# A change to a kernel

A Trainium2 kernel in raw Bass. Each change is traced through the code before it is run; then its result is given, and at the end why.

## The inputs

From the reference program:

~~~python
kernel_name = 'mk_prb_d1_jaxref_r8_4c99b2'
~~~

The reference program's inputs, by name, type and shape:

~~~text
L0_attn_x: float32 [8, 512, 128]
L0_attn_ln_w: float32 [128]
L0_attn_ln_b: float32 [128]
L0_attn_uv_w: float32 [640, 128]
L0_attn_uv_b: float32 [640]
L0_attn_gamma: float32 [2, 128]
L0_attn_beta: float32 [2, 128]
L0_attn_w: float32 [127]
L0_attn_o_w: float32 [128, 256]
L0_attn_o_b: float32 [128]
L0_ffn_W_router: float32 [128, 8]
L0_ffn_W_up: float32 [8, 128, 512]
L0_ffn_W_down: float32 [8, 512, 128]
L0_ffn_W_sh_up: float32 [128, 512]
L0_ffn_W_sh_down: float32 [512, 128]
~~~

## The kernel

This version passes the check below. Parts that the changes do not touch are left out, as marked.

~~~python
from contextlib import ExitStack
import numpy as np
import concourse.bass as bass
from concourse import mybir
from concourse.bass import ds
F32 = mybir.dt.float32
F32R = mybir.dt.float32r
I32 = mybir.dt.int32
ALU = mybir.AluOpType
ACT = mybir.ActivationFunctionType
AX = mybir.AxisListType
P = 128
B, T, D = 8, 512, 128
NT = B * T // P
TB = T // P
EU = 256
S = 128
HALF = S // 2
NE, H, TOPK = 8, 512, 2
HC = H // P
WREL = 127
EPS = 1e-5
START = 1
ROUNDS = 1 + 2 * NE * H // 1024
SLOT_TILES = TOPK * NT + NE
TOKEN, FIRST, ROW_W = D, D + 1, D + 2
SPARE = 1 + TOPK * NT * P
RESULT_ROWS = SPARE + SLOT_TILES * P + NT * P
# ... lines 29 to 35 stand in the diff
def shape_constants():
    c = np.zeros((P, C_W), np.float32)
# ... lines 38 to 45 stand in the diff
    angle = (np.arange(T, dtype=np.float32)[None, :] * inv[:, None]).astype(np.float64)
    c[:, C_COS:C_COS + T] = np.concatenate([np.cos(angle), np.cos(angle)])
    c[:, C_SIN:C_SIN + T] = np.concatenate([-np.sin(angle), np.sin(angle)])
    return c
def build(nc, x, ln_w, ln_b, uv_w, uv_b, gamma, beta, w, o_w, o_b,
          w_router, w_up, w_down, w_sh_up, w_sh_down, consts, out):
    x_v = x.rearrange("b (t p) d -> p (b t) d", p=P)
    out_v = out.rearrange("b (t p) d -> p (b t) d", p=P)
    slots_in = nc.dram_tensor("slots_in", (SLOT_TILES * P, ROW_W), F32).ap()
    results = nc.dram_tensor("results", (RESULT_ROWS, D), F32).ap()
    by_distance = nc.dram_tensor("by_distance", (1, 2 * T), F32).ap()
    slots_in_v = slots_in.rearrange("(s p) d -> p s d", p=P)
    results_v = results[1:SPARE].rearrange("(k n p) d -> p k n d", k=TOPK, p=P)
    with ExitStack() as ctx:
# ... lines 60 to 63 left out
        def sem(name):
            return ctx.enter_context(nc.semaphore(name))
        uvw_hi, uvw_lo = sb("uvw_hi", [P, UVC], F32R), sb("uvw_lo", [P, UVC], F32R)
        ow_hi, ow_lo = sb("ow_hi", [P, 2 * D], F32R), sb("ow_lo", [P, 2 * D], F32R)
# ... lines 68 to 71 left out
        x_all = sb("x_all", [P, NT, D])
        xs2, xs1, spare = sb("xs2", [P, TB, D]), sb("xs1", [P, TB, ROW_W]), sb("spare", [P, TB, D])
# ... lines 74 to 81 left out
        bias_t = sb("bias_t", [P, BIAS_W])
        cst = sb("cst", [P, C_COS])
        ident, below = cst[:, C_ID:C_ID + P], cst[:, C_LT:C_LT + P]
        ones = sb("ones", [P, P])
        zeros = spare[:, :, :].rearrange("p t d -> p (t d)")[:, 0:ROW_W]
        w_sb = sb("w_sb", [1, WREL])
        work = sb("work", [P, 8192])
        def cut(at, shape):
            n = int(np.prod(shape))
            v = work[:, at:at + n]
            names = "abcd"[:len(shape)]
            return v.rearrange(f"p ({' '.join(names)}) -> p {' '.join(names)}", **dict(zip(names, shape)))
        stage = cut(0, (2, 1024))
        uv_raw, ow_raw = cut(4096, (5, P)), cut(4096 + 640, (2, P))
# ... lines 96 to 105 stand in the diff
        ut = cut(1024, (2, T))
        vf = cut(2048, (TB, EU))
        rot1, rot2 = cut(3072, (2, T)), cut(4096, (2, T))
        kern = cut(5120, (2, T))
        sh = cut(6144, (2, T))
        out_t = cut(7168, (T,))
        sq = cut(7680, (T,)), spare[:, :, :].rearrange("p t d -> p (t d)")
        hid = cut(0, (2, H))
        slot_x = cut(1024, (2, 2, ROW_W))
# ... lines 115 to 119 left out
        neg_mean, minus_half = sb("neg_mean", [P, NT]), sb("minus_half", [P, NT])
        inv1, var2, inv2 = sb("inv1", [P, NT]), sb("var2", [P, NT]), sb("inv2", [P, NT])
        lnw_c, lnb_c, ob_c = sb("lnw_c", [P, 1]), sb("lnb_c", [P, 1]), sb("ob_c", [P, 1])
        uvb_c, uvbias = sb("uvb_c", [P, 4]), sb("uvbias", [P, 4])
        vb_bc = sb("vb_bc", [P, EU])
        gam, gam_sw = sb("gam", [P, 2]), sb("gam_sw", [P, 2])
        bet, bet_sw = sb("bet", [P, 2]), sb("bet_sw", [P, 2])
        wr = sb("wr", [P, NE])
        probs = sb("probs", [P, NT, NE])
        denom = sb("denom", [P, NT])
        weight = sb("weight", [P, TOPK, NT])
# ... lines 131 to 134 left out
        first_e = sb("first_e", [P, NT])
# ... lines 136 to 141 left out
        banks = [bank(f"bank{i}") for i in range(8)]
        ld = {n: sem(f"ld_{n}") for n in
              ("cst", "cols", "wide", "cos_sin", "uv", "ow", "x0", "x1", "x2", "x3", "w", "dist", "bias")}
        ld_w = [sem(f"ld_w{i}") for i in range(ROUNDS)]
        zero_filled, tokens_sent = sem("zero_filled"), sem("tokens_sent")
        zeros_set = sem("zeros_set")
        pads_set, dist_made, bias_turned = sem("pads_set"), sem("dist_made"), sem("bias_turned")
        bias_kept = sem("bias_kept")
        uv_turned, uv_copied, uv_bias_mm = sem("uv_turned"), sem("uv_copied"), sem("uv_bias_mm")
# ... lines 151 to 158 stand in the diff
        xs2_made, xs1_made, slots_now_made = sem("xs2_made"), sem("xs1_made"), sem("slots_now_made")
        ring_ready = sem("ring_ready")
        x2_hi_made, x2_lo_made, x1_hi_made, x1_lo_made = sem("x2_hi_made"), sem("x2_lo_made"), sem("x1_hi_made"), sem("x1_lo_made")
        silu_b_made, ut_made, v_biased, v_hi_made, v_lo_made = (
            sem("silu_b_made"), sem("ut_made"), sem("v_biased"), sem("v_hi_made"), sem("v_lo_made"))
        rot1_made, rot2_made, rot_sum, qk_made, qk_hi_made, qk_lo_made = (
            sem("rot1_made"), sem("rot2_made"), sem("rot_sum"), sem("qk_made"), sem("qk_hi_made"), sem("qk_lo_made"))
        kern_biased, kern_made, k_hi_made, k_lo_made, av_done = (
            sem("kern_biased"), sem("kern_made"), sem("k_hi_made"), sem("k_lo_made"), sem("av_done"))
        g_made, g_hi_made, g_lo_made = sem("g_made"), sem("g_hi_made"), sem("g_lo_made")
        sh_relu, sh_sq, sh_hi_made, sh_lo_made, shdn_done = (
            sem("sh_relu"), sem("sh_sq"), sem("sh_hi_made"), sem("sh_lo_made"), sem("shdn_done"))
        out_acc, out_t_made, out_turned, rows_added, mixed = (
            sem("out_acc"), sem("out_t_made"), sem("out_turned"), sem("rows_added"), sem("mixed"))
        ld_slots = [sem("ld_slots0"), sem("ld_slots1")]
        dest_parts, dest_made, returning = sem("dest_parts"), sem("dest_made"), sem("returning")
        returned = [sem(f"returned{i}") for i in range(4)]
        sx_turned, sx_hi_made, sx_lo_made, up_done, relu_done, hid_made, hid_turned, hid_hi_made, hid_lo_made, dn_done, y_made = (
            sem("sx_turned"), sem("sx_hi_made"), sem("sx_lo_made"), sem("up_done"), sem("relu_done"), sem("hid_made"),
            sem("hid_turned"), sem("hid_hi_made"), sem("hid_lo_made"), sem("dn_done"), sem("y_made"))
        sending = sem("sending")
        fetched = [sem(f"fetched{i}") for i in range(4)]
        half_sum, added, sum_made, stored = sem("half_sum"), sem("added"), sem("sum_made"), sem("stored")
# ... lines 182 to 189 left out
        RING = ["x2", "x1", "base", "bsw", "v0", "v1", "sh0", "sh1", "u0", "u1", "qk0", "qk1", "qk2", "qk3", "sh2", "sh3"]
# ... lines 191 to 223 left out
            for k in range(SLOT_TILES, STEPS):
                step(Tile(0, k), k % 4, load(Tile(0, k)) if load else None)
        @block.sync
        def _(sp):
            sp.dma_start(uv_raw, uv_w.rearrange("(c p) h -> p c h", p=P)).then_inc(ld["uv"], 16)
            sp.dma_start(ow_raw, o_w.rearrange("p (c e) -> p c e", c=2)).then_inc(ld["ow"], 16)
            for c in range(4):
                n = NT // 4
                sp.dma_start(x_all[:, c * n:(c + 1) * n, :], x_v[:, c * n:(c + 1) * n, :]).then_inc(ld[f"x{c}"], 16)
# ... lines 233 to 240 stand in the diff
                dst, e = stage[:, r % 2, :], (r - 1) % 4 * 2
                if r <= 4:
                    sp.dma_start(dst.rearrange("p (e h) -> p e h", e=2),
                                 w_up[e:e + 2].rearrange("e d h -> d e h")).then_inc(ld_w[r], 16)
                else:
                    sp.dma_start(dst.rearrange("p (e c d) -> p e c d", e=2, c=HC),
                                 w_down[e:e + 2].rearrange("e (c p) d -> p e c d", p=P)).then_inc(ld_w[r], 16)
            sp.wait_ge(tokens_sent, 16 * TOPK * NT)
            sp.wait_ge(mixed, START + B)
            n_pairs = SLOT_TILES // 4
            def load_group(at, h):
                sp.dma_start(slot_x[:, h], slots_in_v[:, at, :]).then_inc(ld_slots[h], 16)
            for h in range(2):
                load_group(slice(2 * h, 2 * h + 2), h)
            with sp.Fori(0, n_pairs - 1) as i:
                for h in range(2):
                    sp.wait_ge(sx_turned, i * 4 + (2 * h + 2))
                    sp.wait_ge(dest_made, i * 4 + (2 * h + 2))
                    load_group(ds(i * 4 + (2 * h + 4), 2), h)
            for r in range(4):
                sp.wait_ge(returned[r], 16 * n_pairs)
            n = NT // 4
            for c in range(4):
                for k in range(TOPK):
                    sp.dma_start(picked[:, c, k], results_v[:, k, c * n:(c + 1) * n, :]).then_inc(fetched[c], 16)
            for c in range(4):
                sp.wait_ge(sum_made, c + 1)
                sp.dma_start(out_v[:, c * n:(c + 1) * n, :], x_all[:, c * n:(c + 1) * n, :]).then_inc(stored, 16)
# ... lines 269 to 280 stand in the diff
            cols(lnw_c[:, :], ln_w.rearrange(as_col, a=1))
            cols(lnb_c[:, :], ln_b.rearrange(as_col, a=1))
            cols(ob_c[:, :], o_b.rearrange(as_col, a=1))
            cols(uvb_c[:, 0:2], uv_b[0:EU].rearrange("(a p) -> p a", p=P))
            cols(uvb_c[:, 2:3], uv_b[2 * EU:2 * EU + S].rearrange(as_col, a=1))
            cols(uvb_c[0:HALF, 3:4], uv_b[2 * EU + HALF:2 * EU + S].rearrange(as_col, a=1))
            cols(uvb_c[HALF:S, 3:4], uv_b[2 * EU:2 * EU + HALF].rearrange(as_col, a=1))
            for dst, dst_sw, src in ((gam, gam_sw, gamma), (bet, bet_sw, beta)):
                cols(dst[:, :], src.rearrange("a s -> s a"))
# ... lines 290 to 312 stand in the diff
            def of_ring(name, b):
                act.wait_ge(ring_ready, START + b * NRING + (RING.index(name) + 1))
                return ring(name)[:, :]
            def rows_hi(b):
                act.copy(x2_hi[:, :], of_ring("x2", b)).then_inc(x2_hi_made, 1)
                act.copy(x1_hi[:, :], of_ring("x1", b)).then_inc(x1_hi_made, 1)
            def base_silu(b):
                act.wait_ge(rot_sum, START + b)
                act.wait_ge(rot2_made, START + b)
                for n, name in enumerate(("base", "bsw")):
                    act.activation(silu_b[:, n, :], of_ring(name, b), ACT.Silu, bias=uvbias[:, 2 + n:3 + n])\
                       .then_inc(silu_b_made, 1)
            def v_silu(b):
                for n in range(2):
                    act.wait_ge(v_biased, START + b * 2 + (n + 1))
                    act.wait_ge(av_done, START + b * TB)
# ... lines 329 to 331 left out
            def u_silu(b):
                act.wait_ge(g_lo_made, START + b * 2)
                for n in range(2):
                    act.activation(ut[:, n, :], of_ring(f"u{n}", b), ACT.Silu, bias=uvbias[:, n:n + 1])\
                       .then_inc(ut_made, 1)
            def shared_relu(b, c):
                product = of_ring(f"sh{c}", b)
                act.wait_ge(sh_sq, START + b * HC + (c - 1) if c >= 2 else START + b * HC)
                act.wait_ge(sh_hi_made, START + b * HC + (c - 1) if c >= 2 else START + b * HC)
                act.activation(sh[:, c % 2, :], product, ACT.Relu).then_inc(sh_relu, 1)
            def shared_hi(b, c):
                act.wait_ge(sh_relu, START + b * HC + (c + 1))
                act.wait_ge(shdn_done, START + b * HC + (c - 1) if c >= 2 else START + b * HC)
                act.activation(sh_hi[:, c % 2, :], sh[:, c % 2, :], ACT.Square).then_inc(sh_hi_made, 1)
            def kernel_hi(b, j):
                act.wait_ge(kern_made, b * TB + (j + 1))
                act.wait_ge(av_done, START + b * TB + (j - 1) if j >= 2 else START + b * TB)
                act.copy(k_hi[:, j % 2, :], kern[:, j % 2, :]).then_inc(k_hi_made, 1)
            def gated_hi(b):
                for n in range(2):
                    act.wait_ge(g_made, START + b * 2 + (n + 1))
                    act.wait_ge(out_acc, START + b)
                    act.copy(g_hi[:, n, :], ut[:, n, :]).then_inc(g_hi_made, 1)
            def output_out(b):
                act.wait_ge(out_acc, START + b + 1)
                act.wait_ge(out_turned, START + b)
                act.activation(out_t, P_OUT[:, :], ACT.Identity, bias=ob_c[:, :]).then_inc(out_t_made, 1)
# ... lines 359 to 389 left out
            act.wait_ge(mixed, START + B)
            def step(s, j, _):
                if s.exists():
# ... lines 393 to 395 left out
                    act.copy(x1_hi[:, j % 2 * P:j % 2 * P + P], P_SX[j % 2][:, 0:P]).then_inc(sx_hi_made, 1)
                n, h = s.back(LAG_HT), (j - LAG_HT) % 2
                if n.exists():
# ... lines 399 to 401 left out
                    act.copy(sh_hi[:, h, :], P_HT[h][:, :]).then_inc(hid_hi_made, 1)
                n, h = s.back(LAG_UP), (j - LAG_UP) % 2
                if n.exists():
                    act.wait_ge(up_done, n.plus(1))
                    if n.is_at_least(2):
                        act.wait_ge(hid_turned, n.plus(-1))
                    act.activation(hid[:, h, :], P_UP[h][:, :], ACT.Relu).then_inc(relu_done, 1)
                    act.wait_ge(relu_done, n.plus(1))
                    act.activation(hid[:, h, :], hid[:, h, :], ACT.Square).then_inc(hid_made, 1)
# ... lines 411 to 417 stand in the diff
                count[chain.name] = count.get(chain.name, 0) + 1
                ins.then_inc(chain, 1)
                dve.wait_ge(chain, count[chain.name])
            dve.memset(zeros, 0.0).then_inc(zeros_set, 1)
# ... lines 422 to 427 stand in the diff
                with dve.Fori(0, n // 4) as i:
                    for k in range(4):
                        at = ds(i * 4 + (c * n + k), 1)
                        dve.bn_stats(st[:, at, :].rearrange("p a s -> p (a s)"),
                                     x_all[:, at, :].rearrange("p a d -> p (a d)")).then_inc(stat_chain, 1)
            dve.wait_ge(stat_chain, NT)
            count[stat_chain.name] = NT
            dve.tensor_tensor(mean_s[:, :], st[:, :, 1], st[:, :, 4], ALU.add)
            dve.tensor_tensor(mean_d[:, :], st[:, :, 1], st[:, :, 4], ALU.subtract)
            link(stat_chain, dve.tensor_tensor(var_s[:, :], st[:, :, 2], st[:, :, 5], ALU.add))
            dve.tensor_scalar(neg_mean[:, :], mean_s[:, :], -0.5, None, ALU.mult)
            dve.tensor_scalar(var_s[:, :], var_s[:, :], 1.0 / D, None, ALU.mult)
            link(stat_chain, dve.tensor_tensor(mean_d[:, :], mean_d[:, :], mean_d[:, :], ALU.mult))
            link(stat_chain, dve.scalar_tensor_tensor(var_s[:, :], mean_d[:, :], 0.25, var_s[:, :], ALU.mult, ALU.add))
            dve.tensor_scalar(inv1[:, :], var_s[:, :], EPS, None, ALU.add).then_inc(var_made, 1)
            dve.wait_ge(inv1_made, 1)
# ... lines 444 to 477 stand in the diff
                dve.tensor_scalar(rot_b[:, n, :], cos_sin[:, 1, :], gam_sw[:, n:n + 1], None, ALU.mult)
                link(prep_chain, dve.tensor_scalar(rot_d[:, n, :], cos_sin[:, 0, :], bet[:, n:n + 1], None, ALU.mult))
# ... lines 480 to 519 stand in the diff
                src, dst, by = sums[:, n % 2], sums[:, (n + 1) % 2], 1 << n
                link(route_chain, dve.tensor_tensor(dst[:, 16:16 + NT, :], src[:, 16:16 + NT, :],
                                                    src[:, 16 - by:16 - by + NT, :], ALU.add))
            run = sums[:, 1]
            link(route_chain, dve.tensor_scalar(tiles_i[:, :], run[:, 15 + NT, :], float(P - 1), None, ALU.add))
            link(route_chain, dve.tensor_scalar(tiles_n[:, :], tiles_i[:, :], 7, None, ALU.logical_shift_right))
            link(route_chain, dve.tensor_copy(ends[:, 0, 4:], tiles_n[:, :]))
            for n in range(3):
                src, dst, by = ends[:, n % 2], ends[:, (n + 1) % 2], 1 << n
                link(route_chain, dve.tensor_tensor(dst[:, 4:], src[:, 4:], src[:, 4 - by:4 - by + NE], ALU.add))
            link(route_chain, dve.tensor_scalar(starts[:, :], ends[:, 1, 3:3 + NE], float(P), None, ALU.mult))
            link(route_chain, dve.tensor_tensor(place, run[:, 15:15 + NT, :],
                                                starts[:, :].unsqueeze(1).broadcast_to([P, NT, NE]), ALU.add))
            link(route_chain, dve.tensor_tensor(place.rearrange(flat), banks[0][:, 0:NT * NE],
                                                place.rearrange(flat), ALU.add))
            for k, which in enumerate((first, second)):
# ... lines 536 to 544 stand in the diff
                ends[:, 0, 4:].unsqueeze(1).broadcast_to([P, SLOT_TILES, NE]), ALU.is_ge))
            link(route_chain, dve.tensor_reduce(owner_f[:, :], after, AX.X, ALU.add))
# ... lines 547 to 557 stand in the diff
                    last = dve.tensor_scalar(rows[:, t, 0:D], x_all[:, at, :].rearrange("p a d -> p (a d)"),
                                             neg_mean[:, at], inv[:, at], ALU.add, ALU.mult)
                return last
            def second_norm(b, first=False):
                if not first:
                    dve.wait_ge(ring_ready, START + b * NRING - (NRING - 1))
                normalized(xs2, inv2, b).then_inc(xs2_made, 1)
            def first_norm(b, first=False):
                if not first:
                    dve.wait_ge(ring_ready, START + b * NRING - (NRING - 2))
                    dve.wait_ge(tokens_sent, b * (16 * TOPK * TB))
# ... lines 569 to 572 left out
                normalized(xs1, inv1, b).then_inc(xs1_made, 1)
                dve.tensor_copy(slot_now[:, :, :], slot_i[:, :, ds(b * TB, TB)]).then_inc(slots_now_made, 1)
            def rows_lo(b):
                dve.wait_ge(x2_hi_made, b + 1)
                dve.tensor_tensor(x2_lo[:, :], ring("x2")[:, :], x2_hi[:, :].bitcast(F32), ALU.subtract).then_inc(x2_lo_made, 1)
                dve.wait_ge(x1_hi_made, b + 1)
                dve.tensor_tensor(x1_lo[:, :], ring("x1")[:, :], x1_hi[:, :].bitcast(F32), ALU.subtract).then_inc(x1_lo_made, 1)
            def rotate_base(b):
                dve.wait_ge(silu_b_made, START + b * 2 + 1)
                dve.wait_ge(qk_lo_made, START + b)
                dve.tensor_tensor(rot1, silu_b[:, 0:1, :].broadcast_to([P, 2, T]), rot_a[:, :, :], ALU.mult)\
                   .then_inc(rot1_made, 1)
            def rotate_sum(b):
                dve.wait_ge(rot1_made, b + 1)
                dve.wait_ge(rot2_made, START + b + 1)
                dve.tensor_tensor(rot1, rot1, rot2, ALU.add).then_inc(rot_sum, 1)
                dve.wait_ge(rot_sum, START + b + 1)
                dve.tensor_tensor(rot1, rot1, rot_d[:, :, :], ALU.add).then_inc(qk_made, 1)
            def qk_split(b):
                dve.wait_ge(qk_hi_made, b + 1)
                dve.wait_ge(qk_made, b + 1)
                dve.tensor_tensor(qk_lo[:, :, :], rot1, qk_hi[:, :, :].bitcast(F32), ALU.subtract).then_inc(qk_lo_made, 1)
            def v_bias(b):
                dve.wait_ge(v_lo_made, START + b * 2)
                for n in range(2):
                    dve.wait_ge(ring_ready, START + b * NRING + (RING.index(f"v{n}") + 1))
                    dve.tensor_tensor(vf[:, 2 * n:2 * n + 2, :], ring(f"v{n}")[:, :].rearrange("p (t e) -> p t e", t=2),
                                      vb_bc[:, :].unsqueeze(1).broadcast_to([P, 2, EU]), ALU.add).then_inc(v_biased, 1)
            def shared_lo(b, c):
                dve.wait_ge(sh_hi_made, START + b * HC + (c + 1))
                dve.wait_ge(sh_sq, START + b * HC + (c + 1))
                dve.tensor_tensor(sh_lo[:, c % 2, :], sq[c % 2], sh_hi[:, c % 2, :].bitcast(F32), ALU.subtract)\
                   .then_inc(sh_lo_made, 1)
            def kernel_square(b, j):
                dve.wait_ge(ring_ready, START + b * NRING + (RING.index(f"qk{j}") + 1))
                if j >= 2:
                    dve.wait_ge(k_lo_made, b * TB + (j - 1))
                at = (TB - 1 - j) * P
                dve.scalar_tensor_tensor(kern[:, j % 2, :], ring(f"qk{j}")[:, :], float(S) ** -0.5,
                                         bias_t[:, at:at + T], ALU.mult, ALU.add).then_inc(kern_biased, 1)
                dve.wait_ge(kern_biased, START + b * TB + (j + 1))
                dve.scalar_tensor_tensor(kern[:, j % 2, :], kern[:, j % 2, :], 0.0, kern[:, j % 2, :],
                                         ALU.max, ALU.mult).then_inc(kern_made, 1)
            def kernel_lo(b, j):
                dve.wait_ge(k_hi_made, b * TB + (j + 1))
                dve.wait_ge(kern_made, b * TB + (j + 1))
                dve.tensor_tensor(k_lo[:, j % 2, :], kern[:, j % 2, :], k_hi[:, j % 2, :].bitcast(F32), ALU.subtract)\
                   .then_inc(k_lo_made, 1)
            def gate(b):
                for n in range(2):
                    dve.wait_ge(av_done, START + b * TB + TB)
                    dve.wait_ge(ut_made, START + b * 2 + (n + 1))
                    dve.tensor_tensor(ut[:, n, :], P_AV[n][:, :], ut[:, n, :], ALU.mult).then_inc(g_made, 1)
            def gated_lo(b):
                for n in range(2):
                    dve.wait_ge(g_hi_made, b * 2 + (n + 1))
                    dve.wait_ge(g_made, START + b * 2 + (n + 1))
                    dve.tensor_tensor(g_lo[:, n, :], ut[:, n, :], g_hi[:, n, :].bitcast(F32), ALU.subtract)\
                       .then_inc(g_lo_made, 1)
            def mix(b):
                dve.wait_ge(out_turned, START + b + 1)
                dve.wait_ge(rows_added, b + 1)
                rows = x_all[:, ds(b * TB, TB), :]
                dve.tensor_tensor(rows, P_FIN[:, :].rearrange("p (t d) -> p t d", t=TB), rows, ALU.add).then_inc(mixed, 1)
# ... lines 637 to 674 left out
            def step(s, j, _):
# ... lines 676 to 689 left out
                if s.exists():
                    dve.wait_ge(sx_hi_made, s.plus(1))
                    at = j % 2 * P
# ... lines 693 to 708 left out
            for c in range(4):
                dve.wait_ge(fetched[c], TOPK * 16)
                for k in range(TOPK):
                    with dve.Fori(0, n // 4) as i:
                        for t in range(4):
                            at = ds(i * 4 + (c * n + t), 1)
                            rows = x_all[:, at, :].rearrange("p a d -> p (a d)")
# ... lines 716 to 723 left out
        def _(pool):
            for s in (rot2_made, v_lo_made, sh_sq):
                pool.sem_inc(s, START)
            pool.wait_ge(pads_set, 1)
            pool.wait_ge(var_made, 1)
            pool.tensor_tensor(inv1[:, :], inv1[:, :], minus_half[:, :], ALU.pow).then_inc(inv1_made, 1)
            pool.wait_ge(var2_made, 1)
            pool.tensor_tensor(inv2[:, :], inv2[:, :], minus_half[:, :], ALU.pow).then_inc(inv2_made, 1)
            for r in range(ROUNDS):
                for k in range(2):
                    pool.wait_ge(w_hi_made, 2 * r + k + 1)
                    pool.tensor_tensor(part_of("lo", r, k), stage[:, r % 2, k * H:(k + 1) * H],
                                       part_of("hi", r, k).bitcast(F32), ALU.subtract).then_inc(w_lo_made, 1)
            pool.wait_ge(w_lo_made, 2 * ROUNDS)
            pool.wait_ge(routed, 1)
            def rotate_swapped(b):
                pool.wait_ge(silu_b_made, START + b * 2 + 2)
                pool.wait_ge(rot_sum, START + b)
# ... lines 742 to 744 left out
            def send(t):
                for k in range(TOPK):
                    pool.indirect_dma_start(slots_in, bass.IndirectOffsetOnAxis(slot_now[:, k, t:t + 1], 0),
                                            xs1[:, t, :], None).then_inc(tokens_sent, 16)
            def v_split(b, n):
                pool.wait_ge(v_hi_made, b * 2 + (n + 1))
                pool.wait_ge(av_done, START + b * TB)
# ... lines 752 to 755 left out
            def shared_square(b, c):
                pool.wait_ge(sh_relu, START + b * HC + (c + 1))
                pool.wait_ge(sh_lo_made, START + b * HC + (c - 1) if c >= 2 else START + b * HC)
                pool.tensor_tensor(sq[c % 2], sh[:, c % 2, :], sh[:, c % 2, :], ALU.mult).then_inc(sh_sq, 1)
            def add_rows(b):
                rows = x_all[:, ds(b * TB, TB), :]
                pool.wait_ge(xs1_made, b + 1)
                pool.tensor_tensor(rows, rows, xs1[:, :, 0:D], ALU.add).then_inc(rows_added, 1)
            def turn(b, first, last):
                pool.wait_ge(slots_now_made, b + 1)
                pool.wait_ge(xs1_made, b + 1)
                pool.sem_inc(sending, 1)
# ... lines 768 to 780 left out
            pool.wait_ge(zero_filled, 16)
# ... lines 782 to 784 left out
            def step(s, j, _):
                n, k = s.back(LAG_BACK), (j - LAG_BACK) % 4
                if n.exists():
                    pool.wait_ge(y_made, n.plus(1))
                    pool.sem_inc(returning, 1)
# ... lines 790 to 792 left out
        @block.tensor
        def _(pe):
            for s in (logits_made, rx_turned, shdn_done, av_done, out_acc, out_turned, ring_ready):
                pe.sem_inc(s, START)
            def product(dst, w_hi, w_lo, m_hi, m_lo, start=True, stop=True):
                pe.matmul(dst, w_hi, m_lo, start=start, stop=False)
                pe.matmul(dst, w_lo, m_hi, start=False, stop=False)
                return pe.matmul(dst, w_hi, m_hi, start=False, stop=stop)
            pe.wait_ge(ld["cst"], 16)
# ... lines 802 to 834 stand in the diff
            pe.matmul(banks[1][:, 0:NT * NE], ones[:, :], picks, start=True, stop=True).then_inc(counted, 1)
            pe.wait_ge(w_lo_made, 2)
            pe.wait_ge(routed, 1)
            pe.wait_ge(bias_kept, 1)
            def ring_free(name, b):
                at = RING.index(name)
                reader = {"x2": (x2_lo_made, 1, 0), "x1": (x1_lo_made, 1, 0), "v0": (v_biased, 2, 0), "v1": (v_biased, 2, 1),
                          "base": (silu_b_made, 2, 0), "bsw": (silu_b_made, 2, 1), "u0": (ut_made, 2, 0), "u1": (ut_made, 2, 1)}
                for c in range(4):
                    reader[f"sh{c}"], reader[f"qk{c}"] = (sh_relu, 4, c), (kern_biased, 4, c)
                read, per, k = reader[RING[at - 4]]
                pe.wait_ge(read, START + b * per if at < 4 else START + b * per + (k + 1))
            def turned(name, b, made, rows):
                pe.wait_ge(made, b + 1)
                ring_free(name, b)
                for t in range(TB):
                    last = pe.transpose(ring(name)[:, t * P:(t + 1) * P], rows[:, t, 0:D], ident)
                last.then_inc(ring_ready, 1)
# ... lines 853 to 856 left out
            def v_part(b, n):
                ring_free(f"v{n}", b)
                for t in range(2):
                    rows = slice((2 * n + t) * P, (2 * n + t + 1) * P)
# ... lines 861 to 867 left out
            def shared_down(b, c):
                pe.wait_ge(sh_lo_made, START + b * HC + (c + 1))
# ... lines 870 to 876 left out
            def values(b, j):
                pe.wait_ge(k_lo_made, b * TB + (j + 1))
                if j == 0:
                    pe.wait_ge(v_lo_made, START + b * 2 + 2)
                    pe.wait_ge(g_made, START + b * 2)
# ... lines 882 to 885 left out
            def output(b):
                for e in range(2):
                    pe.wait_ge(g_lo_made, START + b * 2 + (e + 1))
# ... lines 889 to 891 left out
            def output_turned(b):
                pe.wait_ge(out_t_made, START + b + 1)
                pe.wait_ge(mixed, START + b)
# ... lines 895 to 900 left out
            def base_part(b):
                pe.wait_ge(x2_lo_made, START + b + 1)
                uv_part("base", b, BASE)
                uv_part("bsw", b, BSW)
            def turn(b, first, last):
                v_part(b, 0)
                v_part(b, 1)
                pe.wait_ge(x1_lo_made, START + b + 1)
# ... lines 909 to 912 left out
                pe.wait_ge(qk_lo_made, START + b + 1)
# ... lines 914 to 951 left out
            def step(s, j, experts):
# ... lines 953 to 968 left out
                if n.exists():
# ... lines 970 to 972 left out
                    rows = slice(h * P, (h + 1) * P)
# ... lines 974 to 977 left out
                if n.exists():
# ... lines 979 to 982 left out
                    for c in range(HC):
                        rows = slice(c * P, (c + 1) * P)
# ... lines 985 to 1009 left out
~~~

## The check

Each version is built for the chip and then run in the instruction-level simulator with its race detector on. The run must end, and the outputs must be finite and agree with the reference within bounds. A version can fail by a data race, a semaphore race, a deadlock, NaN or inf, wrong values, a read of memory that it has not written, or a refusal by the build. The simulator fills memory that was never written with NaN and refuses most reads of bytes that still belong to an earlier tile.

## Change 1, to the kernel above

~~~diff
--- before.py
+++ after.py
@@ -29,7 +29,7 @@
 BIAS_W = T + (TB - 1) * P
 UVC = 768
 BASE, BSW = 512, 640
-C_ID, C_LT, C_REV, C_TIE, C_EXPERT, C_ROW = 0, 128, 256, 384, 448, 456
+C_ID, C_LT, C_REV, C_ORDER, C_ROW = 0, 128, 256, 384, 392
 C_COS = C_ROW + SLOT_TILES
 C_SIN = C_COS + T
 C_W = C_SIN + T
@@ -38,8 +38,7 @@
     c[:, C_ID:C_ID + P] = np.eye(P)
     c[:, C_REV:C_REV + P] = np.eye(P)[::-1]
     c[:, C_LT:C_LT + P] = np.triu(np.ones((P, P)), 1)
-    c[:, C_TIE:C_TIE + 64] = np.tril(np.ones((NE, NE)), -1).reshape(1, 64)
-    c[:, C_EXPERT:C_EXPERT + NE] = np.arange(NE)
+    c[:, C_ORDER:C_ORDER + NE] = NE - np.arange(NE)
     c[:, C_ROW:C_ROW + SLOT_TILES] = SPARE + np.arange(P)[:, None] + P * np.arange(SLOT_TILES)[None, :]
     part = np.arange(HALF, dtype=np.float32) / np.float32(HALF)
     inv = np.power(10000.0, part.astype(np.float64)).astype(np.float32)
@@ -96,10 +95,12 @@
         cos_sin = cut(4096 + 896, (2, T))
         uvt = cut(4096 + 1920, (UVC,))
         lnb_bc = cut(4096 + 2688, (P,))
-        beats, ties = cut(4096, (NT, NE, NE)), cut(6144, (NT, NE, NE))
-        rank, first, second, chosen, prod, place = [cut(2048 + k * NT * NE, (NT, NE)) for k in range(6)]
+        route_rows = xs1[:, :, 0:D], cut(6912, (TB, D))
+        route_xt = xs2[:, :, :], cut(7424, (TB, D))
+        others, first, second, chosen, prod, place = [cut(2048 + k * NT * NE, (NT, NE)) for k in range(6)]
+        best = cut(3584 + 256, (TOPK, NT))
         after = cut(4096, (SLOT_TILES, NE))
-        sums = cut(6144, (2, 16 + NT, NE))
+        sums = cut(4992, (2, 16 + NT, NE))
         dist_row = work[0:1, 2048:2048 + 2 * T]
         st = cut(3584, (NT, 6))
         silu_b = cut(0, (2, T))
@@ -151,8 +152,7 @@
         uv_split, rot_made, prep_chain = sem("uv_split"), sem("rot_made"), sem("prep_chain")
         w_hi_made, w_lo_made = sem("w_hi_made"), sem("w_lo_made")
         var_made, inv1_made, var2_made, inv2_made = sem("var_made"), sem("inv1_made"), sem("var2_made"), sem("inv2_made")
-        inv1_eps = sem("inv1_eps")
-        stat_chain, route_chain, pool_chain = sem("stat_chain"), sem("route_chain"), sem("pool_chain")
+        stat_chain, route_chain = sem("stat_chain"), sem("route_chain")
         rx_made, rx_turned, rx_copied, logits_made, probs_made = (
             sem("rx_made"), sem("rx_turned"), sem("rx_copied"), sem("logits_made"), sem("probs_made"))
         chosen_made, counted, routed = sem("chosen_made"), sem("counted"), sem("routed")
@@ -233,8 +233,6 @@
             sp.dma_start(stage[:, 0, 0:H], w_sh_up).then_inc(ld_w[0], 16)
             sp.dma_start(stage[:, 0, H:2 * H].rearrange("p (c d) -> p c d", c=HC),
                          w_sh_down.rearrange("(c p) d -> p c d", p=P)).then_inc(ld_w[0], 16)
-            sp.wait_ge(zeros_set, 1)
-            sp.dma_start(slots_in_v, zeros.unsqueeze(1).broadcast_to([P, SLOT_TILES, ROW_W])).then_inc(zero_filled, 16)
             for r in range(1, ROUNDS):
                 if r >= 2:
                     sp.wait_ge(w_lo_made, 2 * (r - 1))
@@ -269,12 +267,11 @@
             sp.wait_ge(stored, 4 * 16)
         @block.scalar
         def _(act):
-            for s in (rx_copied, probs_made, out_t_made, sh_relu, sh_hi_made, silu_b_made, ut_made):
+            for s in (out_t_made, sh_relu, sh_hi_made, silu_b_made, ut_made):
                 act.sem_inc(s, START)
             def cols(dst, src):
                 act.dma_start(dst, src, allow_slow_non_contiguous=True).then_inc(ld["cols"], 16)
             act.dma_start(cst[:, :], consts[:, 0:C_COS]).then_inc(ld["cst"], 16)
-            act.dma_start(cos_sin, consts[:, C_COS:C_W].rearrange("p (a t) -> p a t", a=2)).then_inc(ld["cos_sin"], 16)
             act.dma_start(w_sb[:, :], w.rearrange("(a n) -> a n", a=1)).then_inc(ld["w"], 16)
             act.dma_start(vb_bc[:, :], uv_b[EU:2 * EU].rearrange("(a e) -> a e", a=1).broadcast_to([P, EU])).then_inc(ld["wide"], 16)
             as_col = "(p a) -> p a"
@@ -290,23 +287,20 @@
                 cols(dst_sw[0:HALF, :], src[:, HALF:S].rearrange("a s -> s a"))
                 cols(dst_sw[HALF:S, :], src[:, 0:HALF].rearrange("a s -> s a"))
             cols(wr[:, :], w_router)
+            act.dma_start(cos_sin, consts[:, C_COS:C_W].rearrange("p (a t) -> p a t", a=2)).then_inc(ld["cos_sin"], 16)
             act.wait_ge(dist_made, 1)
             act.dma_start(by_distance, dist_row[:, :]).then_inc(ld["dist"], 16)
             act.wait_ge(ld["dist"], 16)
             act.dma_start(bias_t[:, :], bass.AP(by_distance.tensor, by_distance.offset, [[1, P], [1, BIAS_W]])).then_inc(ld["bias"], 16)
-            with act.Fori(0, B // 2) as i:
-                for h in range(2):
-                    act.wait_ge(rx_turned, START + i * 2 + (h + 1))
-                    act.wait_ge(logits_made, START + i * 2)
-                    dst = xs2 if h == 0 else spare
-                    act.copy(dst[:, :, :].rearrange("p t d -> p (t d)"), banks[h][:, :]).then_inc(rx_copied, 1)
-                    act.wait_ge(logits_made, START + i * 2 + (h + 1))
-                    act.activation(probs[:, ds(i * 2 * TB + h * TB, TB), :].rearrange("p t e -> p (t e)"),
-                                   banks[2 + h][:, 0:TB * NE], ACT.Sigmoid).then_inc(probs_made, 1)
             for r in range(ROUNDS):
                 act.wait_ge(ld_w[r], 32 if r == 0 else 16)
                 for k in range(2):
                     act.copy(part_of("hi", r, k), stage[:, r % 2, k * H:(k + 1) * H]).then_inc(w_hi_made, 1)
+                if r == 2:
+                    act.wait_ge(zeros_set, 1)
+                    act.dma_start(slots_in_v, zeros.unsqueeze(1).broadcast_to([P, SLOT_TILES, ROW_W])).then_inc(zero_filled, 16)
+            act.wait_ge(logits_made, START + B)
+            act.activation(probs[:, :, :].rearrange("p t e -> p (t e)"), banks[2][:, 0:NT * NE], ACT.Sigmoid).then_inc(probs_made, 1)
             act.wait_ge(uv_split, 1)
             act.wait_ge(w_lo_made, 2 * ROUNDS)
             act.wait_ge(routed, 1)
@@ -411,7 +405,7 @@
             expert_steps(act, step)
         @block.vector
         def _(dve):
-            for s in (rot_sum, g_lo_made, sh_lo_made, qk_lo_made, mixed, g_made, kern_biased, x2_lo_made, x1_lo_made, v_biased):
+            for s in (rx_copied, rot_sum, g_lo_made, sh_lo_made, qk_lo_made, mixed, g_made, kern_biased, x2_lo_made, x1_lo_made, v_biased):
                 dve.sem_inc(s, START)
             count = {}
             def link(chain, ins):
@@ -422,6 +416,16 @@
             dve.memset(ones[:, :], 1.0)
             dve.memset(ends[:, :, :], 0.0)
             dve.memset(minus_half[:, :], -0.5).then_inc(pads_set, 1)
+            def turned(n):
+                end = w_sb[0:1, n - 1:n]
+                return bass.AP(end.tensor, end.offset, [list(end.ap[0]), [-1, n]])
+            dve.wait_ge(ld["w"], 16)
+            top = T - (WREL + 1) // 2 + 1
+            dve.tensor_copy(dist_row[:, 0:top], w_sb[:, WREL - 1:WREL].broadcast_to([1, top]))
+            dve.tensor_copy(dist_row[:, top:top + WREL - 1], turned(WREL - 1))
+            dve.tensor_copy(dist_row[:, top + WREL - 1:top + 2 * WREL - 1], turned(WREL))
+            low = top + 2 * WREL - 1
+            dve.tensor_copy(dist_row[:, low:2 * T], w_sb[:, 0:1].broadcast_to([1, 2 * T - low])).then_inc(dist_made, 1)
             for c in range(4):
                 dve.wait_ge(ld[f"x{c}"], 16)
                 n = NT // 4
@@ -444,34 +448,32 @@
             link(stat_chain, dve.tensor_tensor(var2[:, :], var_s[:, :], inv1[:, :], ALU.mult))
             link(stat_chain, dve.tensor_tensor(var2[:, :], var2[:, :], inv1[:, :], ALU.mult))
             dve.tensor_scalar(inv2[:, :], var2[:, :], EPS, None, ALU.add).then_inc(var2_made, 1)
+            with dve.Fori(0, B // 2) as i:
+                for h in range(2):
+                    for t in range(TB):
+                        at = ds(i * (2 * TB) + (h * TB + t), 1)
+                        last = dve.tensor_scalar(route_rows[h][:, t, :], x_all[:, at, :].rearrange("p a d -> p (a d)"),
+                                                 neg_mean[:, at], inv1[:, at], ALU.add, ALU.mult)
+                    last.then_inc(rx_made, 1)
+                for h in range(2):
+                    dve.wait_ge(rx_turned, START + i * 2 + (h + 1))
+                    dve.wait_ge(logits_made, START + i * 2)
+                    dve.tensor_copy(route_xt[h].rearrange("p t d -> p (t d)"), banks[h][:, :]).then_inc(rx_copied, 1)
             dve.wait_ge(inv2_made, 1)
             link(stat_chain, dve.tensor_tensor(inv2[:, :], inv2[:, :], inv1[:, :], ALU.mult))
-            def turned(n):
-                end = w_sb[0:1, n - 1:n]
-                return bass.AP(end.tensor, end.offset, [list(end.ap[0]), [-1, n]])
-            dve.wait_ge(ld["w"], 16)
-            top = T - (WREL + 1) // 2 + 1
-            dve.tensor_copy(dist_row[:, 0:top], w_sb[:, WREL - 1:WREL].broadcast_to([1, top]))
-            dve.tensor_copy(dist_row[:, top:top + WREL - 1], turned(WREL - 1))
-            dve.tensor_copy(dist_row[:, top + WREL - 1:top + 2 * WREL - 1], turned(WREL))
-            low = top + 2 * WREL - 1
-            dve.tensor_copy(dist_row[:, low:2 * T], w_sb[:, 0:1].broadcast_to([1, 2 * T - low])).then_inc(dist_made, 1)
             dve.wait_ge(ld["cols"], 14 * 16)
             dve.wait_ge(ld["wide"], 16)
             dve.wait_ge(uv_turned, 1)
-            dve.tensor_copy(uvt[:, 0:512], banks[0][:, :])
-            dve.tensor_copy(uvt[:, BASE:BASE + S], banks[1][:, 0:S])
-            dve.tensor_copy(uvt[:, BSW:BSW + HALF], banks[1][:, HALF:S])
-            dve.tensor_copy(uvt[:, BSW + HALF:UVC], banks[1][:, 0:HALF])
-            dve.tensor_copy(ow_hi[:, :], banks[1][:, S:S + 2 * D])
+            dve.tensor_copy(uvt[:, 0:512], banks[4][:, :])
+            dve.tensor_copy(uvt[:, BASE:BASE + S], banks[5][:, 0:S])
+            dve.tensor_copy(uvt[:, BSW:BSW + HALF], banks[5][:, HALF:S])
+            dve.tensor_copy(uvt[:, BSW + HALF:UVC], banks[5][:, 0:HALF])
+            dve.tensor_copy(ow_hi[:, :], banks[5][:, S:S + 2 * D])
             link(prep_chain, dve.tensor_copy(lnb_bc, lnb_c[:, :].broadcast_to([P, P])))
             link(prep_chain, dve.tensor_scalar(uvw_hi[:, :], uvt, lnw_c[:, :], None, ALU.mult))
             dve.scalar_tensor_tensor(uvw_lo[:, :], uvt, lnw_c[:, :], uvw_hi[:, :].bitcast(F32), ALU.mult, ALU.subtract)
-            dve.tensor_tensor(ow_lo[:, :], banks[1][:, S:S + 2 * D], ow_hi[:, :].bitcast(F32), ALU.subtract)\
+            dve.tensor_tensor(ow_lo[:, :], banks[5][:, S:S + 2 * D], ow_hi[:, :].bitcast(F32), ALU.subtract)\
                .then_inc(uv_copied, 1)
-            dve.wait_ge(uv_bias_mm, 1)
-            dve.tensor_tensor(uvbias[:, :], banks[2][:, 0:4], uvb_c[:, :], ALU.add)
-            dve.tensor_tensor(vb_bc[:, :], banks[3][:, 0:EU], vb_bc[:, :], ALU.add).then_inc(uv_split, 1)
             dve.wait_ge(ld["cos_sin"], 16)
             for n in range(2):
                 dve.tensor_scalar(rot_a[:, n, :], cos_sin[:, 0, :], gam[:, n:n + 1], None, ALU.mult)
@@ -480,40 +482,36 @@
                 last = dve.scalar_tensor_tensor(rot_d[:, n, :], cos_sin[:, 1, :], bet_sw[:, n:n + 1], rot_d[:, n, :],
                                                 ALU.mult, ALU.add)
             last.then_inc(rot_made, 1)
-            dve.wait_ge(zero_filled, 16)
-            with dve.Fori(0, B) as b:
-                dve.wait_ge(rx_turned, START + b)
-                for t in range(TB):
-                    at = ds(b * TB + t, 1)
-                    last = dve.tensor_scalar(xs1[:, t, 0:D], x_all[:, at, :].rearrange("p a d -> p (a d)"),
-                                             neg_mean[:, at], inv1[:, at], ALU.add, ALU.mult)
-                last.then_inc(rx_made, 1)
-            dve.wait_ge(probs_made, START + B)
-            p_other = probs[:, :, :].unsqueeze(2).broadcast_to([P, NT, NE, NE])
-            p_own = probs[:, :, :].unsqueeze(3).broadcast_to([P, NT, NE, NE])
-            tie = cst[:, C_TIE:C_TIE + 64].rearrange("p (a e f) -> p a e f", a=1, e=NE).broadcast_to([P, NT, NE, NE])
-            dve.tensor_tensor(beats, p_other, p_own, ALU.is_gt)
-            link(route_chain, dve.tensor_tensor(ties, p_other, p_own, ALU.is_equal))
-            link(route_chain, dve.tensor_tensor(ties, ties, tie, ALU.mult))
-            link(route_chain, dve.tensor_tensor(beats, beats, ties, ALU.add))
+            dve.wait_ge(probs_made, 1)
             dve.wait_ge(ld["dist"], 16)
-            link(route_chain, dve.tensor_reduce(rank, beats, AX.X, ALU.add))
+            flat = "p t e -> p (t e)"
+            every = [P, NT, NE]
+            order = cst[:, C_ORDER:C_ORDER + NE].unsqueeze(1).broadcast_to(every)
+            for k, (which, p) in enumerate(((first, probs[:, :, :]), (second, others))):
+                link(route_chain, dve.tensor_reduce(weight[:, k, :], p, AX.X, ALU.max))
+                link(route_chain, dve.tensor_tensor(prod, p, weight[:, k, :].unsqueeze(2).broadcast_to(every), ALU.is_equal))
+                link(route_chain, dve.tensor_tensor(prod, prod, order, ALU.mult))
+                link(route_chain, dve.tensor_reduce(best[:, k, :], prod, AX.X, ALU.max))
+                link(route_chain, dve.tensor_tensor(which, prod, best[:, k, :].unsqueeze(2).broadcast_to(every), ALU.is_equal))
+                if k == 0:
+                    link(route_chain, dve.scalar_tensor_tensor(others.rearrange(flat), first.rearrange(flat), -2.0,
+                                                               probs[:, :, :].rearrange(flat), ALU.mult, ALU.add))
+            dve.tensor_tensor(chosen.rearrange(flat), first.rearrange(flat), second.rearrange(flat), ALU.add)\
+               .then_inc(chosen_made, 1)
             dve.memset(sums, 0.0)
-            flat = "p t e -> p (t e)"
-            dve.tensor_scalar(first.rearrange(flat), rank.rearrange(flat), 0.0, None, ALU.is_equal)
-            dve.tensor_scalar(second.rearrange(flat), rank.rearrange(flat), 1.0, None, ALU.is_equal)
-            dve.tensor_scalar(chosen.rearrange(flat), rank.rearrange(flat), 1.5, None, ALU.is_lt)\
-               .then_inc(chosen_made, 1)
-            dve.wait_ge(chosen_made, 1)
-            link(route_chain, dve.tensor_tensor(prod, probs[:, :, :], first, ALU.mult))
-            link(route_chain, dve.tensor_reduce(weight[:, 0, :], prod, AX.X, ALU.add))
-            link(route_chain, dve.tensor_tensor(prod, probs[:, :, :], second, ALU.mult))
-            link(route_chain, dve.tensor_reduce(weight[:, 1, :], prod, AX.X, ALU.add))
+            dve.tensor_scalar(first_e[:, :], best[:, 0, :], -1.0, float(NE), ALU.mult, ALU.add)
             link(route_chain, dve.tensor_tensor(denom[:, :], weight[:, 0, :], weight[:, 1, :], ALU.add))
             link(route_chain, dve.tensor_scalar(denom[:, :], denom[:, :], 1e-6, None, ALU.add))
             link(route_chain, dve.reciprocal(denom[:, :], denom[:, :]))
             for k in range(TOPK):
                 dve.tensor_tensor(weight[:, k, :], weight[:, k, :], denom[:, :], ALU.mult)
+            dve.wait_ge(uv_bias_mm, 1)
+            dve.tensor_tensor(uvbias[:, :], banks[6][:, 0:4], uvb_c[:, :], ALU.add)
+            dve.tensor_tensor(vb_bc[:, :], banks[7][:, 0:EU], vb_bc[:, :], ALU.add).then_inc(uv_split, 1)
+            dve.wait_ge(bias_turned, 2)
+            for n in range(2):
+                last = dve.tensor_copy(bias_t[:, n * (BIAS_W // 2):(n + 1) * (BIAS_W // 2)], banks[4 + n][:, 0:BIAS_W // 2])
+            last.then_inc(bias_kept, 1)
             dve.wait_ge(counted, 1)
             link(route_chain, dve.tensor_copy(sums[:, 0, 16:, :].rearrange(flat), banks[1][:, 0:NT * NE]))
             for n in range(5):
@@ -536,9 +534,6 @@
                 link(route_chain, dve.tensor_tensor(prod, place, which[:, :, :], ALU.mult))
                 link(route_chain, dve.tensor_reduce(slot_f[:, k, :], prod, AX.X, ALU.add))
             dve.tensor_copy(slot_i[:, :, :].rearrange("p k t -> p (k t)"), slot_f[:, :, :].rearrange("p k t -> p (k t)"))
-            link(route_chain, dve.tensor_tensor(prod, first, cst[:, C_EXPERT:C_EXPERT + NE].unsqueeze(1).broadcast_to([P, NT, NE]),
-                                                ALU.mult))
-            link(route_chain, dve.tensor_reduce(first_e[:, :], prod, AX.X, ALU.add))
             link(route_chain, dve.tensor_scalar(ends[:, 0, 4:], ends[:, 1, 4:], float(P), float(SPARE), ALU.mult, ALU.add))
             link(route_chain, dve.tensor_tensor(
                 after, cst[:, C_ROW:C_ROW + SLOT_TILES].unsqueeze(2).broadcast_to([P, SLOT_TILES, NE]),
@@ -547,11 +542,6 @@
             dve.tensor_scalar(owner[:, :], owner_f[:, :], float(NE - 1), None, ALU.min).then_inc(routed, 1)
             dve.wait_ge(w_lo_made, 2 * ROUNDS)
             dve.wait_ge(routed, 1)
-            dve.wait_ge(bias_turned, 2)
-            for n in range(2):
-                link(prep_chain, dve.tensor_copy(bias_t[:, n * (BIAS_W // 2):(n + 1) * (BIAS_W // 2)],
-                                                 banks[4 + n][:, 0:BIAS_W // 2]))
-            dve.sem_inc(bias_kept, 1)
             def normalized(rows, inv, b):
                 for t in range(TB):
                     at = ds(b * TB + t, 1)
@@ -802,33 +792,33 @@
             pe.wait_ge(ld["uv"], 16)
             pe.wait_ge(ld["ow"], 16)
             for c in range(4):
-                pe.transpose(banks[0][:, c * P:(c + 1) * P], uv_raw[:, c, :], ident)
-            pe.transpose(banks[1][:, 0:P], uv_raw[:, 4, :], ident)
+                pe.transpose(banks[4][:, c * P:(c + 1) * P], uv_raw[:, c, :], ident)
+            pe.transpose(banks[5][:, 0:P], uv_raw[:, 4, :], ident)
             for c in range(2):
-                last = pe.transpose(banks[1][:, (c + 1) * P:(c + 2) * P], ow_raw[:, c, :], ident)
+                last = pe.transpose(banks[5][:, (c + 1) * P:(c + 2) * P], ow_raw[:, c, :], ident)
             last.then_inc(uv_turned, 1)
-            pe.wait_ge(uv_copied, 1)
-            for n, at in enumerate((0, P, BASE, BSW)):
-                pe.matmul(banks[2][:, n:n + 1], uvt[:, at:at + P], lnb_c[:, :], start=True, stop=True)
-            pe.matmul(banks[3][:, 0:EU], lnb_bc, uvt[:, EU:2 * EU], start=True, stop=True).then_inc(uv_bias_mm, 1)
-            pe.wait_ge(ld["bias"], 16)
-            for n in range(2):
-                pe.matmul(banks[4 + n][:, 0:BIAS_W // 2], cst[:, C_REV:C_REV + P],
-                          bias_t[:, n * (BIAS_W // 2):(n + 1) * (BIAS_W // 2)], start=True, stop=True).then_inc(bias_turned, 1)
-            pe.wait_ge(uv_split, 1)
+            pe.wait_ge(ld["cols"], 14 * 16)
             with pe.Fori(0, B // 2) as i:
                 for h in range(2):
                     pe.wait_ge(rx_made, i * 2 + (h + 1))
                     pe.wait_ge(rx_copied, START + i * 2)
                     for t in range(TB):
-                        last = pe.transpose(banks[h][:, t * P:(t + 1) * P], xs1[:, t, 0:D], ident)
+                        last = pe.transpose(banks[h][:, t * P:(t + 1) * P], route_rows[h][:, t, :], ident)
                     last.then_inc(rx_turned, 1)
+                for h in range(2):
                     pe.wait_ge(rx_copied, START + i * 2 + (h + 1))
-                    pe.wait_ge(probs_made, START + i * 2)
-                    rows = xs2 if h == 0 else spare
                     for t in range(TB):
-                        last = pe.matmul(banks[2 + h][:, t * NE:(t + 1) * NE], rows[:, t, :], wr[:, :], start=True, stop=True)
+                        last = pe.matmul(banks[2][:, ds(i * (2 * TB * NE) + (h * TB + t) * NE, NE)], route_xt[h][:, t, :], wr[:, :],
+                                         start=True, stop=True)
                     last.then_inc(logits_made, 1)
+            pe.wait_ge(uv_copied, 1)
+            for n, at in enumerate((0, P, BASE, BSW)):
+                pe.matmul(banks[6][:, n:n + 1], uvt[:, at:at + P], lnb_c[:, :], start=True, stop=True)
+            pe.matmul(banks[7][:, 0:EU], lnb_bc, uvt[:, EU:2 * EU], start=True, stop=True).then_inc(uv_bias_mm, 1)
+            pe.wait_ge(ld["bias"], 16)
+            for n in range(2):
+                pe.matmul(banks[4 + n][:, 0:BIAS_W // 2], cst[:, C_REV:C_REV + P],
+                          bias_t[:, n * (BIAS_W // 2):(n + 1) * (BIAS_W // 2)], start=True, stop=True).then_inc(bias_turned, 1)
             pe.wait_ge(chosen_made, 1)
             picks = chosen.rearrange("p t e -> p (t e)")
             pe.matmul(banks[0][:, 0:NT * NE], below, picks, start=True, stop=True)
~~~

### Trace

1. Hunks in order.
- Constants: C_TIE and C_EXPERT go, C_ORDER (384..391) comes, C_ROW = 392.
- Cuts: `route_rows`, `route_xt`, `others`, `best` are new; `sums` moves to 4992.
- Semaphores: inv1_eps and pool_chain go.
- SP: the zero fill leaves; ACT issues it at r == 2.
- ACT: START for rx_copied and probs_made goes; the cos_sin load moves later; the routing loop becomes one Sigmoid over banks[2].
- DVE: START for rx_copied; dist_row moves up; a new routing loop; uv turns read banks 4/5, bias sums banks 6/7; top-2 is rewritten; the bias_t copy moves up.
- PE: banks renumbered, the routing loop moves ahead of the uv matmuls, logits land in banks[2] at a dynamic column.

2. Layout of `work`, in floats.
- stage 0..2047; six [32,8] cuts 2048..3583; st 3584..3775; best 3840..3903.
- uv_raw 4096..4735; ow_raw ..4991; cos_sin 4992..6015; uvt 6016..6783; lnb_bc 6784..6911.
- route_rows[1] 6912..7423; route_xt[1] 7424..7935, below 8192.
- sums is 2·48·8 = 768, so 4992..5759: over cos_sin, clear of uvt. after is 72·8 = 576, so 4096..4671, over uv_raw.

Among these, the overlaps are cos_sin/sums, uv_raw/after and dist_row (2048..3071)/others, first, second and chosen.

3. Could `dve.memset(sums, 0.0)` hit cos_sin early? Its load is waited by `dve.wait_ge(ld["cos_sin"], 16)`, and its shown readers are earlier DVE instructions separated by linked waits. `after` follows `uv_turned`, so PE is done with uv_raw. For dist_row, the DMA reads it, and `dve.wait_ge(ld["dist"], 16)` stands before the first write to prod or first. No conflict.

4. Routing loop, i = 0. DVE writes route_rows[0] (xs1) and [1], rx_made 1, 2. PE waits rx_made 1 and rx_copied START+0, transposes to banks[0], rx_turned 2; then banks[1], rx_turned 3. DVE waits rx_turned 2 and logits_made 1, copies banks[0] to xs2, rx_copied 2; then h = 1, rx_copied 3. PE waits rx_copied 2 and multiplies to columns 0..31 of banks[2], logits_made 2; then 32..63, logits_made 3.
For i = 1, DVE's rewrite of both route_rows follows its own wait for rx_turned 3. PE's rewrite of banks[0] waits rx_copied START+2 = 3, so both copies are finished. DVE's rewrite of route_xt waits logits_made 3.
For i = 3, the columns are 192..255, logits_made reaches 9, and ACT waits START + B = 9. The counts close.

5. Is there a bank collision? DVE reads bank h while PE may write bank 1-h or bank 2. ACT reads bank 2 only after all logits, while PE writes 6, 7, 4, 5. The Trainium skill's PSUM page says `first_mm` clears bits over the whole bank, not data; every logit matmul is a complete single group, so earlier columns survive.

6. START moves: rx_copied is now raised only by DVE, START included, before its loop. probs_made has one increment and one printed wait, for 1. No mixed producers appear.

7. Is wr present for the first logit matmul? PE now waits `ld["cols"]` for 14·16. The column DMAs number 7 + 2·3 + 1 = 14, none gated by a wait. lnb_c comes with the same wait. ident comes from ld["cst"].

8. Banks 4/5: DVE reads them for uvt, ow_hi and ow_lo; the last reader increments uv_copied. PE waits `uv_copied` before it writes 6, 7 and then 4/5 with the reversed bias. DVE copies to bias_t after bias_turned 2, when PE no longer reads bias_t. bias_kept rides on the last copy, and PE waits for it before the ring. Banks 6/7 are read after uv_bias_mm, before routed. The removed `pe.wait_ge(uv_split, 1)` leaves uvw_lo and ow_lo covered by uv_copied.

9. Can the engines wait in a ring? DVE does dist first, needing only ld["w"]; ACT needs dist_made, then weight rounds. Those need pool, which needs pads_set, var_made and var2_made, all ahead of DVE's routing loop. Pool's wait on routed comes after its rounds. ACT then waits logits_made 9, which PE and DVE reach with nothing from ACT but the loads it issues before its first wait. DVE waits probs_made after uv_copied; ACT's uv_split wait follows its Sigmoid. DVE sets chosen_made before it waits uv_bias_mm and bias_turned; PE reaches both without chosen_made, then makes counted. The chain is acyclic.

10. Zero fill: zeros is in spare, set before zeros_set. Previously ACT copied into spare; that copy is gone. The next shown writer is sq[1] in pool's shared_square, and `pool.wait_ge(zero_filled, 16)` stands after the definition of turn; the calls are in left-out lines, presumably after it. The same wait orders the indirect writes to slots_in. DVE's removed wait guarded nothing xs1 needs, since zeros does not lie in xs1. SP reads slots_in only after tokens_sent.

11. xs1 and xs2 reuse: DVE writes them again for batch 0 only after routed; the last transpose is covered by rx_turned 9 and the last logit matmul by logits_made, then probs_made.

12. Top-2 by hand, tied probabilities at experts 2 and 5. is_equal gives 1 at both; order gives 6 and 3; best = 6; first is set at 2 alone. Zeros never equal best, as best is at least 1. others = -2·first + p, so expert 2 becomes negative and the rest stay exact. The second pass finds expert 5, order 3. weight holds exact probabilities as maxima. The old strict-lower-index tie rule gives the same picks. first_e = 8 - 6 = 2.

13. Same-engine reads, where the Trainium skill warns that the DRAIN does not make them safe: each reduce, compare and multiply is linked. chosen follows the linked second. denom reads linked weights. The unlinked sums memset, first_e, weight products and bias_t are followed by linked waits before the shown uses. inv1 is guarded by inv1_made; inv2 in pool's hands is untouched by the routing loop.

14. Operand legality: the tensor_tensor forms have at most one PSUM input; the Sigmoid reads 256 fp32 columns in one bank; the largest logit column end is 256. xs2 is contiguous, so its flattening holds; xs1 is sliced per t. Broadcasts are [P,32,8] from matching shapes. Left-out lines could name C_TIE, C_EXPERT or pool_chain, but nothing printed does.

15. Weighing: no printed line gives a fault. The riskiest new access is route_xt and banks[h] being reused across trips, closed by `dve.wait_ge(logits_made, START + i * 2)` and `pe.wait_ge(rx_copied, START + i * 2)`. Next is the zero fill's later position, closed by the pool wait. The remaining doubt is builder handling of the dynamic PSUM output and unseen lines. The expected result is a pass.

Verdict before the run: it passes the check (chance of passing: 86 in 100).

### Result

The version passed the check.

## Why change 1 passed

A near version failed with a data race:

~~~text
RaceCondition: Single-core race (core 0)
WRITE(work) without proper synchronization with prior op READ(work) which is PE instruction #74, but this WRITE is only synchronized with PE instructions through #71.
Prior Instruction I-3124 :  PE Matmult out=[dt.float32@bank6_set+2:[[512, 128], [1, 1]]] in=[dt.float32@lnb_c_set:[[1, 128], [1, 1]], dt.float32@work_set+6528:[[8192, 128], [1, 128]]] start_tensor_calc=True stop_tensor_calc=True tile_size=(128, 128) tile_position=(0, 0) 
Current Instruction I-1175 : DVE Memset out=[dt.float32@work_set+6144:[[8192, 128], [1, 768]]] mode=Const constant=0 
~~~

From that version to this one:

~~~diff
--- before.py
+++ after.py
@@ -101,5 +101,5 @@
         best = cut(3584 + 256, (TOPK, NT))
         after = cut(4096, (SLOT_TILES, NE))
-        sums = cut(6144, (2, 16 + NT, NE))
+        sums = cut(4992, (2, 16 + NT, NE))
         dist_row = work[0:1, 2048:2048 + 2 * T]
         st = cut(3584, (NT, 6))
~~~

The fragile place is `dve.memset(sums, 0.0)`. It runs after DVE has waited for `probs_made`, which orders it only behind the logit matmuls. On PE, the uv bias matmuls now come after those, and they still read `uvt` and `lnb_bc`. DVE waits for `uv_bias_mm` only after the memset, so no wait orders the two.

The address is what keeps this right. `sums` holds 2·48·8 = 768 floats, and `cut(4992, ...)` puts it at 4992..5759. `uvt` starts at 6016 and `lnb_bc` ends at 6911. What `sums` does cover is `cos_sin`, whose shown readers are earlier DVE instructions separated from the memset by linked waits.

The near version used `cut(6144, ...)`, so `sums` took 6144..6911, over most of `uvt` and all of `lnb_bc`. The message names the pair: the Matmult I-3124 reads `work_set+6528`, which is 6016 + `BASE`, and writes `bank6_set+2`. The DVE Memset I-1175 writes 768 floats from 6144. The write is synchronized with PE only through #71, while the read is #74.

The deciding rule comes from the message: a write must be synchronized with another engine's prior read of the same bytes. The code's offsets remove the shared bytes.

On a chip. No chip run of this version is shown, and a pass in the simulator leaves that open.

The trace in hindsight. Step 2 decided it: "so 4992..5759: over cos_sin, clear of uvt". The recount agrees, as do the 14 column DMAs and `logits_made` at 9. For the memset, step 3 asked only about `cos_sin` and did not say that PE may still be reading `uvt` during the memset; step 15 ranked the `route_xt` and `banks[h]` reuse as riskier. Step 10 rested on left-out lines ("presumably after"), and step 14 left open names in them. The pass settles, for the simulator, the build, the dynamic PSUM column and the zero-fill order.

To carry over. When setup work is reordered across engines and scratch regions share one buffer, list each region's float range against operands that another engine may still be reading at that point. Where no wait orders the pair, the ranges must be disjoint.
